# A change to a kernel

A Trainium2 kernel in raw Bass. Each change is traced through the code before it is run; then its result is given, and at the end why.

## The inputs

From the reference program:

~~~python
kernel_name = 'mk_macaron_d1_jaxref_r8_f149ac'
_drawn_inputs = setup_inputs
def setup_inputs(seed: int=0):
    np.random.seed(seed)
    _w = jnp.asarray
    def _L0_attn_setup():
        import jax, jax.numpy as jnp
        import numpy as np
        H = 512
        D = H // 4
        key = jax.random.key(seed)
        k1, k2, k3, k4, k5 = jax.random.split(key, 5)
        x = jax.random.normal(k1, (4, 512, H), dtype=jnp.float32)
        s_in = 1.0 / np.sqrt(H)
        Wqkv = jax.random.normal(k2, (H, 3 * D), dtype=jnp.float32) * s_in
        bqkv = jax.random.normal(k3, (3 * D,), dtype=jnp.float32) * 0.01
        Wo = jax.random.normal(k4, (D, H), dtype=jnp.float32) * (1.0 / np.sqrt(D))
        bo = jax.random.normal(k5, (H,), dtype=jnp.float32) * 0.01
        return {'x': x, 'Wqkv': Wqkv, 'bqkv': bqkv, 'Wo': Wo, 'bo': bo}
    _L0_attn_in = _L0_attn_setup()
    def _L0_ffn_setup():
        import jax, jax.numpy as jnp
        import numpy as np
        TOP_K = 2
        key = jax.random.key(seed)
        k0, k1, k2 = jax.random.split(key, 3)
        B, S, D, H, E = (4, 256, 512, 512, 8)
        sc = 1.0 / np.sqrt(D).astype(np.float32)
        x = jax.random.normal(k0, (B, S, D), dtype=jnp.float32)
        W_gate = jax.random.normal(k1, (D, E), dtype=jnp.float32) * sc
        b_gate = jnp.zeros((E,), dtype=jnp.float32)
        W_e = jax.random.normal(k2, (E, D, H), dtype=jnp.float32) * sc
        b_e = jnp.zeros((E, H), dtype=jnp.float32)
        return {'x': x, 'W_gate': W_gate, 'b_gate': b_gate, 'W_e': W_e, 'b_e': b_e}
    _L0_ffn_in = _L0_ffn_setup()
    _d = {'L0_attn_x': _L0_attn_in['x'], 'L0_attn_Wqkv': _L0_attn_in['Wqkv'], 'L0_attn_bqkv': _L0_attn_in['bqkv'], 'L0_attn_Wo': _L0_attn_in['Wo'], 'L0_attn_bo': _L0_attn_in['bo'], 'L0_ffn_W_gate': _L0_ffn_in['W_gate'], 'L0_ffn_b_gate': _L0_ffn_in['b_gate'], 'L0_ffn_W_e': _L0_ffn_in['W_e'], 'L0_ffn_b_e': _L0_ffn_in['b_e']}
    _x0 = _d['L0_attn_x']
    _d['L0_attn_x'] = jax.random.normal(jax.random.fold_in(jax.random.key(seed), 1), (4, 256, 512), dtype=_x0.dtype)
    del _x0
    return _d
def setup_inputs(seed=0):
    import zlib
    import numpy as np
    out = dict(_drawn_inputs(seed))
    spreads = {'L0_ffn_b_gate': (0.0, 0.1), 'L0_ffn_b_e': (0.0, 0.1)}
    factors = {'L0_attn_bqkv': 2.964, 'L0_attn_bo': 4.171}
    for name, (base, spread) in spreads.items():
        noise = np.random.default_rng([zlib.crc32(name.encode()), seed]).standard_normal(out[name].shape)
        drawn = base * np.exp(spread * noise) if base else spread * noise
        out[name] = jnp.asarray(drawn.astype(out[name].dtype))
    for name, factor in factors.items():
        out[name] = (out[name] * factor).astype(out[name].dtype)
    return out
~~~

## The kernel

This version passes the check below. Parts that the changes do not touch are left out, as marked.

~~~python
from contextlib import ExitStack
import concourse.bass as bass
from concourse import mybir
P = 128
ALU = mybir.AluOpType
ACT = mybir.ActivationFunctionType
F32 = mybir.dt.float32
F32R = mybir.dt.float32r
BF16 = mybir.dt.bfloat16
I32 = mybir.dt.int32
U32 = mybir.dt.uint32
AX_X = mybir.AxisListType.X
EPS = 1e-5
TOP_K = 2
def macaron_kernel(nc, x_in, w_qkv, b_qkv, w_o, b_o, w_gate, b_gate, w_e, b_e, out):
    B, S, H = x_in.shape
    E, _, HO = w_e.shape
    D = w_o.shape[0]
    T = B * S
    NT = T // P
    NC = H // P
    TB = S // P
    J = NT * TOP_K
    JB = TB * TOP_K
    NS = T * TOP_K // P + E - 1
    WE = NC * H
# ... lines 27 to 32 stand in the diff
    out_rows = out.rearrange("b s h -> (b s) h")
    with ExitStack() as ctx:
        def sb(name, shape, dt=F32, at=ctx):
            return at.enter_context(nc.sbuf_tensor(name, shape, dt))
        def psum(name, shape):
            return ctx.enter_context(nc.psum_tensor(name, shape, F32))
        def sem(name):
            return ctx.enter_context(nc.semaphore(name))
        xn_dram = [nc.dram_tensor(f"xn_dram{f}", [T, H], F32, kind="Internal") for f in range(2)]
        z_dram = [nc.dram_tensor(f"z_dram{f}", [TOP_K * T, H], F32, kind="Internal") for f in range(2)]
        XN = 4
        XG = 3
        YB = 3
        ZB = 2
        MR = 8
        x = sb("x", [P, NT, H])
        whi = sb("whi", [P, E * WE], F32R)
        with ExitStack() as loading:
            raw = sb("raw", [P, E * WE], at=loading)
# ... lines 52 to 58 stand in the diff
        wg = sb("wg", [P, NC, E])
        bg = sb("bg", [E, 1])
        bv_bc = sb("bv_bc", [P, D])
# ... lines 62 to 64 left out
        var_eps = sb("var_eps", [P, MR])
        rstd = sb("rstd", [P, MR])
        neg_half = sb("neg_half", [P, TB])
# ... lines 68 to 73 stand in the diff
        ones = sb("ones", [P, P], BF16)
        iota_e = sb("iota_e", [P, E])
        iota_r = sb("iota_r", [P, P], BF16)
        iota_t = sb("iota_t", [P, NS])
        thresh = sb("thresh", [P, E, NT])
# ... lines 79 to 103 stand in the diff
        pinv = sb("pinv", [P, TB])
        with ExitStack() as shared:
            xn = sb("xn", [P, XN, H], at=shared)
# ... lines 107 to 119 stand in the diff
                v_ring = [sb(f"v{i}", [P, TB, D], at=part) for i in range(2)]
                prob = sb("prob", [P, TB, S], at=part)
                pt = sb("pt", [P, TB, S], at=part)
                ot = prob[:, 0, :]
                z_rows = sb("z_rows", [P, ZB, TOP_K, H], at=part)
        with ExitStack() as shared:
            xg = sb("xg", [P, XG, H], at=shared)
            xt_hi = sb("xt_hi", [P, 2, H], F32R, at=shared)
# ... lines 128 to 139 stand in the diff
        v_ps = psum("v_ps", [P, 512])
        sp_ps = psum("sp_ps", [P, 512])
        g_ps = psum("g_ps", [P, 512])
        rk_ps = psum("rk_ps", [P, 512])
        y_ps = [y0_ps, qk_ps]
# ... lines 145 to 147 left out
        rank = rk_ps[:, 0:(NT + 1) * E].rearrange("p (t e) -> p t e", e=E)
        list_ps = g_ps[:, 0:2 * NS].rearrange("p (a t) -> p a t", a=2)
        PE_CONSTS = 3
        CONSTS = 12 + YB
# ... lines 152 to 157 left out
        const_made = sem("const_made")
# ... lines 159 to 169 left out
        xn_stored = [sem(f"xn_stored{s}") for s in range(NT)]
        tp_full = sem("tp_full")
# ... lines 172 to 181 left out
        row_made = sem("row_made")
        row_hot_made = sem("row_hot_made")
# ... lines 184 to 186 left out
        sent_made = sem("sent_made")
        gathered = [sem(f"gathered{s}") for s in range(XG)]
        xt_made = sem("xt_made")
        exp_done = sem("exp_done")
# ... lines 191 to 197 stand in the diff
        bo_added = sem("bo_added")
        qk_done = sem("qk_done")
        qk_copied = sem("qk_copied")
# ... lines 201 to 207 left out
        ot_done = sem("ot_done")
# ... lines 209 to 214 left out
        tp_uses = [u for b in range(B) for u in of("g0", b)] + [("exp0", t) for t in range(NS)]
        tp_uses += of("att", 0)
        norms = [u for b in range(B) for u in of("g0", b)] + of("att", 0) + of("att", 1)
        for b in range(B):
            tp_uses += (of("att", b + 1) if b + 1 < B else []) + (of("g1", b - 1) if b else [])
            norms += (of("g1", b - 1) if b else []) + (of("att", b + 2) if b + 2 < B else [])
        norms += of("g1", B - 1)
        tp_uses += of("g1", B - 1) + [("exp1", t) for t in range(NS)]
        use_no = {u: n for n, u in enumerate(tp_uses)}
        norm_no = {u: n for n, u in enumerate(norms)}
        def xn_slot(n):
            return n if n < NT else n % XN
        def xn_at(n):
            s = xn_slot(n)
            return xn[:, s, :] if s < XN else xn_more[:, s - XN, :]
        def last_in_slot(n):
# ... lines 231 to 237 stand in the diff
        WARM_ATT = 14
        AHEAD = 5
        DVE_HALVES = [1, 3, 5, 7, 12, 13, 14, 15]
# ... lines 241 to 244 left out
        def split_lo(eng, n, done):
            eng.wait_ge(hi_made, n + 1)
            eng.tensor_tensor(half(wlo, n), half(raw, n), half(whi, n).bitcast(F32),
                              ALU.subtract).then_inc(done, 1)
        HEAD, STEP = 2, 6
        LOOPS = (NS - 1 - HEAD) // STEP
        REST = HEAD + LOOPS * STEP
        def slot_uses(ring, s):
            return sum(1 for t in range(NS) if t % ring == s)
        block = ctx.enter_context(nc.Block())
        @block.sync
        def _(sp):
            for b in range(B):
                sp.dma_start(x[:, TB * b:TB * (b + 1), :],
                             x_rows[b * S:(b + 1) * S, :].rearrange("(t p) h -> p t h", p=P)
                             ).then_inc(x_in_sem[b], 16)
            for n in range(2 * E):
                if n >= AHEAD:
                    sp.wait_ge(hi_made, n - AHEAD + 1)
                rows = w_e[n // 2].rearrange("(c p) h -> p c h", p=P)
                sp.dma_start(half(raw, n).rearrange("p (c h) -> p c h", h=H),
                             rows[:, NC // 2 * (n % 2):NC // 2 * (n % 2 + 1), :]
                             ).then_inc(raw_in[n], 16)
            sp.wait_ge(gathered[XG - 1], 16)
            sp.dma_start(wqkv[:], w_qkv.rearrange("(c p) n -> p c n", p=P)).then_inc(att_in, 16)
            sp.dma_start(wo[:], w_o).then_inc(att_in, 16)
            sp.dma_start(bqk[:], b_qkv[0:2 * D].rearrange("(j d) -> d j", j=2),
# ... lines 272 to 305 stand in the diff
            for s in range(YB):
                sp.wait_ge(scattered[s], 16 * 2 * slot_uses(YB, s))
            sp.wait_ge(out_stored, 16 * NT)
        @block.gpsimd
        def _(pool):
            steps = [0]
            def link(ins):
                steps[0] += 1
                ins.then_inc(const_step, 1)
                pool.wait_ge(const_step, steps[0])
            pool.memset(ones_row[:], 1.0).then_inc(const_made, 1)
            link(pool.memset(ident[:], 0.0))
            pool.affine_select(out=ident[:], in_=ident[:], compare_op=ALU.not_equal, fill=1.0, base=0,
                               pattern=[[-1, P]], channel_multiplier=1).then_inc(const_made, 1)
            link(pool.memset(ones[:], 1.0))
            pool.affine_select(out=before[:], in_=ones[:], compare_op=ALU.is_gt, fill=0.0, base=0,
                               pattern=[[1, P]], channel_multiplier=-1).then_inc(const_made, 1)
            pool.memset(neg_half[:], -0.5).then_inc(const_made, 1)
            pool.iota(iota_e[:], pattern=[[1, E]], base=0, channel_multiplier=0,
                      allow_small_or_imprecise_dtypes=True).then_inc(const_made, 1)
            pool.iota(iota_r[:], pattern=[[1, P]], base=0, channel_multiplier=0,
                      allow_small_or_imprecise_dtypes=True).then_inc(const_made, 1)
            pool.iota(iota_t[:], pattern=[[1, NS]], base=0, channel_multiplier=0,
                      allow_small_or_imprecise_dtypes=True).then_inc(const_made, 1)
            pool.iota(thresh[:], pattern=[[0, E], [P, NT]], base=0, channel_multiplier=0,
                      allow_small_or_imprecise_dtypes=True).then_inc(const_made, 1)
            pool.iota(part_id[:], pattern=[[0, 1]], base=0, channel_multiplier=1,
                      allow_small_or_imprecise_dtypes=True).then_inc(const_made, 1)
            pool.iota(place_id[:].rearrange("p (t k) -> p t k", k=TOP_K), pattern=[[P, NT], [T, TOP_K]],
                      base=-NO_PAIR, channel_multiplier=0,
# ... lines 336 to 342 stand in the diff
            def deviations(kind, b):
                n = norm_no[(kind, TB * b)]
                s = n % MR
# ... lines 346 to 350 left out
            def gather(f, t):
                if t >= XG:
                    pool.wait_ge(tp_full, use_no[(f"exp{f}", t - XG)] + 1)
                pool.indirect_dma_start(
                    out=xg[:, t % XG, :], out_offset=None, in_=xn_dram[f][:, :],
                    in_offset=bass.IndirectOffsetOnAxis(ap=tok[:, t:t + 1], axis=0)
                ).then_inc(gathered[t % XG], 16)
            def scatter(f, t):
                pool.wait_ge(yrow_made, f * NS + t + 1)
                pool.indirect_dma_start(
                    out=z_dram[f][:, :], out_offset=bass.IndirectOffsetOnAxis(ap=place[:, t:t + 1], axis=0),
                    in_=yrow[:, t % YB, :], in_offset=None, bounds_check=TOP_K * T - 1, oob_is_err=False
                ).then_inc(scattered[t % YB], 16)
            def experts(f):
                pool.wait_ge(tok_made, f + 1)
                for s in range(NT):
                    pool.wait_ge(xn_stored[s], 16 * stores_from(s, len(norms) if f else NT))
                for t in range(XG + 1):
                    gather(f, t)
                for t in range(NS):
# ... lines 371 to 382 stand in the diff
                    pool.wait_ge(xn_made, norm_no[("att", i)] + 1)
# ... lines 384 to 390 stand in the diff
            for n in POOL_HALVES:
                split_lo(pool, n, lo_made_pool)
            experts(0)
# ... lines 394 to 396 left out
            add_bo(0)
            add_bo(1)
# ... lines 399 to 405 stand in the diff
                    deviations("att", b + 2)
# ... lines 407 to 414 stand in the diff
            act.dma_start(wg[:], w_gate.rearrange("(c p) e -> p c e", p=P)).then_inc(gate_in, 16)
            act.dma_start(bg[:], b_gate.rearrange("(e a) -> e a", a=1),
# ... lines 417 to 425 left out
            def copy_gate(f, b):
                for i in range(TB * b, TB * (b + 1)):
# ... lines 428 to 431 left out
                    act.wait_ge(tp_full, n + 1)
                    act.activation(xt_gate[:, :, (i % TB) * P:(i % TB + 1) * P],
                                   tp_ps[n % 2][:].rearrange("p (c t) -> p c t", c=NC),
                                   ACT.Copy).then_inc(tp_copied, 1)
            def copy_logits(f, b):
# ... lines 437 to 440 left out
                act.activation(logit_t[:], gate_ps, ACT.Identity, bias=bg[:]).then_inc(gate_copied, 1)
            def copy_att(b):
                for i in range(TB * b, TB * (b + 1)):
# ... lines 444 to 446 left out
                    act.wait_ge(tp_full, n + 1)
                    act.activation(xt_att[:, :, (i % TB) * P:(i % TB + 1) * P],
                                   tp_ps[n % 2][:].rearrange("p (c t) -> p c t", c=NC),
# ... lines 450 to 454 left out
            def experts(f):
                n0 = use_no[(f"exp{f}", 0)]
                def hi_rows(t, full, done):
                    act.wait_ge(tp_full, full)
                    if done is not None:
                        act.wait_ge(exp_done, done)
# ... lines 461 to 477 stand in the diff
                with act.Fori(1, LOOPS) as r:
# ... lines 479 to 485 stand in the diff
                act.wait_ge(qk_done, b + 1)
                if b:
                    act.wait_ge(score_done, b)
                for j in range(2):
                    act.activation(qk[:, j, :], qk_ps[:, j * S:(j + 1) * S], ACT.Identity,
                                   bias=bqk[:, j:j + 1]).then_inc(qk_copied, 1)
            def softmax(b):
# ... lines 493 to 496 left out
                for q in range(TB):
                    act.activation(prob[:, q, :], sp_ps[:, q * S:(q + 1) * S], ACT.Exp,
                                   bias=nmax[:, q:q + 1], scale=SCALE,
# ... lines 500 to 513 left out
            for e in BE_ACT:
                act.wait_ge(be_done, e + 1)
                act.activation(be_bc[:, e * H:(e + 1) * H], be_ps[e % len(be_ps)][:], ACT.Copy
# ... lines 517 to 521 left out
            for b in range(B):
                if b + 1 < B:
                    copy_att(b + 1)
                if b == 0:
                    for s in range(YB):
                        act.wait_ge(scattered[s], 16 * slot_uses(YB, s))
# ... lines 528 to 547 left out
        def _(pe):
            def warm_up(n, bank=rk_ps):
                for _ in range(n):
                    pe.matmul(bank[:], ones[:], ones[:].unsqueeze(1).broadcast_to([P, 4, P]),
                              start=True, stop=True)
            def broadcast_be(e):
                if e >= len(be_ps):
                    pe.wait_ge(be_copied, e - len(be_ps) + 1)
                pe.matmul(be_ps[e % len(be_ps)][:], ones_row[:], be_bc[0:1, e * H:(e + 1) * H],
                          start=True, stop=True).then_inc(be_done, 1)
            def transpose_xn(kind, b):
                for i in range(TB * b, TB * (b + 1)):
# ... lines 560 to 566 left out
                    for c in range(NC):
                        last = pe.transpose(tp_ps[n % 2][:, c * P:(c + 1) * P],
                                            xn_at(m)[:, c * P:(c + 1) * P], ident[:])
                    last.then_inc(tp_full, 1)
            exp_uses = {n: int(kind[-1]) * NS + t for n, (kind, t) in enumerate(tp_uses) if kind[:3] == "exp"}
            def gate(f, b):
# ... lines 573 to 575 left out
                for c in range(NC):
                    last = pe.matmul(gate_ps, wg[:, c, :], xt_gate[:, c, :],
                                     start=(c == 0), stop=(c == NC - 1))
# ... lines 579 to 584 left out
            def count(f, b):
# ... lines 586 to 588 left out
                elif f:
                    pe.wait_ge(rank_read, B + 1)
                for i in range(TB * b, TB * (b + 1)):
                    for k in range(TOP_K):
                        pe.matmul(rank[:, i, :], before[:], onehot[:, i, k, :],
                                  start=(i == 0 and k == 0), stop=False, skip_group_check=True)
                        rest = onehot[:, i, k, :].unsqueeze(1).broadcast_to([P, NT - i, E])
                        last = pe.matmul(rank[:, i + 1:NT + 1, :], ones[:], rest,
                                         start=False, stop=(i == NT - 1 and k == TOP_K - 1),
                                         skip_group_check=True)
                last.then_inc(rank_done, 1)
            def token_list(f):
                pe.wait_ge(mark_made, 2 * (f + 1))
                for j in range(J):
                    if j % JB == 0:
                        pe.wait_ge(row_hot_made, (f * J + j) // JB + 1)
                    last = pe.matmul(list_ps, row_hot[:, j, :], mark[:, :, j, :],
                                     start=(j == 0), stop=(j == J - 1))
                last.then_inc(list_done, 1)
                warm_up(WARM[f])
            def experts(f):
                n0 = use_no[(f"exp{f}", 0)]
                def transposes(t, landed, free_sem, free):
                    pe.wait_ge(gathered[t % XG], landed)
                    pe.wait_ge(free_sem, free)
                    for c in range(NC):
                        last = pe.transpose(tp_ps[(n0 + t) % 2][:, c * P:(c + 1) * P],
                                            xg[:, t % XG, c * P:(c + 1) * P], ident[:])
                    last.then_inc(tp_full, 1)
                def product(t, tile_no, copied, made, read):
                    e = pe.value_load(eid[0:1, bass.ds(tile_no, 1)], min_val=0, max_val=E - 1)
                    pe.wait_ge(tp_copied, copied)
# ... lines 621 to 633 stand in the diff
                    return 16 * (f * slot_uses(XG, t % XG) + t // XG + 1)
                def tile(t):
                    if t + 1 < NS:
                        if t:
# ... lines 638 to 644 stand in the diff
                    warm_up(WARM_SPLIT)
                    pe.wait_ge(lo_made_dve, len(DVE_HALVES))
# ... lines 647 to 651 left out
                with pe.Fori(0, LOOPS) as r:
                    for j in range(STEP):
                        t = HEAD + j
# ... lines 655 to 661 stand in the diff
                pe.wait_ge(tp_copied, use_no[("att", TB * (b + 1) - 1)] + 1)
# ... lines 663 to 669 stand in the diff
                    for c in range(NC):
                        last = pe.matmul(qk_ps[:, j * S:(j + 1) * S], wqkv[:, c, j * D:(j + 1) * D],
                                         xt_att[:, c, :], start=(c == 0), stop=(c == NC - 1))
                last.then_inc(qk_done, 1)
            def project_v(b):
                if b:
                    pe.wait_ge(v_made, b)
                for i in range(TB):
                    for c in range(NC):
                        last = pe.matmul(v_ps[:, i * D:(i + 1) * D], xt_att[:, c, i * P:(i + 1) * P],
                                         wqkv[:, c, 2 * D:3 * D], start=(c == 0), stop=(c == NC - 1))
# ... lines 681 to 703 left out
            def project_out(b):
# ... lines 705 to 708 left out
                for q in range(TB):
                    pe.matmul(y_ps[q][:], ot[:, q * P:(q + 1) * P], wo[:], start=True, stop=True
                              ).then_inc(wo_done, 1)
            pe.wait_ge(const_made, PE_CONSTS)
# ... lines 713 to 715 left out
            for _ in range(2):
# ... lines 717 to 733 left out
            pe.wait_ge(z_first[0][0], 16)
# ... lines 735 to 770 left out
        def _(dve):
            steps = [0]
            def step(ins):
                steps[0] += 1
                ins.then_inc(dve_step, 1)
                return steps[0]
            def link(ins):
                dve.wait_ge(dve_step, step(ins))
            def copy_be(e):
                dve.wait_ge(be_done, e + 1)
                dve.tensor_copy(be_bc[:, e * H:(e + 1) * H], be_ps[e % len(be_ps)][:]).then_inc(be_copied, 1)
            def moments(kind, b):
                n = norm_no[(kind, TB * b)]
                s = n % MR
# ... lines 785 to 791 stand in the diff
                    dve.wait_ge(dve_step, read[i])
                    last = step(dve.bn_aggr(mv[:, s + i, :], stats[:, s + i, :]))
# ... lines 794 to 796 left out
                dve.tensor_scalar(var_eps[:, s:s + TB], mv[:, s:s + TB, 1], EPS, None,
                                  ALU.add).then_inc(var_made, 1)
            def normalise(kind, b):
                for i in range(TB * b, TB * (b + 1)):
                    n = norm_no[(kind, i)]
                    s = n % MR
                    if last_in_slot(n) is not None:
                        dve.wait_ge(tp_full, use_no[norms[last_in_slot(n)]] + 1)
# ... lines 805 to 809 left out
            def choose(f, b):
                m = f * B + b
                dve.wait_ge(logit_done, m + 1)
                tops = [step(dve.max(top[:, i, :], logit_ps[:, i, :])) for i in range(TB)]
                for i in range(TB):
                    dve.wait_ge(dve_step, tops[i])
                    last = dve.max_index(topi[:, i, :], top[:, i, :], logit_ps[:, i, :])
                    if i + 1 < TB:
# ... lines 818 to 826 stand in the diff
            def pick_rank(f, b):
                tiles = slice(TB * b, TB * (b + 1))
                dve.wait_ge(rank_done, f * B + b + 1)
                dve.tensor_tensor(picked[:, tiles], onehot[:, tiles],
                                  rank[:, tiles, :].unsqueeze(2).broadcast_to([P, TB, TOP_K, E]),
                                  ALU.mult).then_inc(rank_read, 1)
            def sum_rank(b):
                tiles = slice(TB * b, TB * (b + 1))
                return dve.tensor_reduce(rank_f[:, pair_columns(b)],
                                         picked[:, tiles].rearrange("p t k e -> p (t k) e"), AX_X, ALU.add)
            def rank_to_int(b):
                return dve.tensor_copy(rank_u[:, pair_columns(b)], rank_f[:, pair_columns(b)])
# ... lines 839 to 844 left out
            def split_rank(f, b):
                pick_rank(f, b)
                dve.wait_ge(rank_read, f * (B + 1) + b + 1)
                link(sum_rank(b))
                link(rank_to_int(b))
                rank_row(b).then_inc(row_made, 1)
                step(rank_tile(b))
            def row_hots(f, b):
                dve.wait_ge(row_made, f * B + b + 1)
                dve.tensor_tensor(row_hot[:, pair_columns(b), :],
                                  iota_r[:].unsqueeze(1).broadcast_to([P, JB, P]),
                                  slot_r[:, pair_columns(b)].unsqueeze(2).broadcast_to([P, JB, P]),
                                  ALU.is_equal).then_inc(row_hot_made, 1)
            def tile_experts(f):
                link(dve.tensor_tensor(passed[:], iota_t[0:1, :].unsqueeze(2).broadcast_to([1, NS, E]),
                                       incl[0:1, :].unsqueeze(1).broadcast_to([1, NS, E]), ALU.is_ge))
# ... lines 861 to 868 stand in the diff
                    dve.tensor_scalar(sent[:], sent_f[:], 16.0, None, ALU.mult).then_inc(sent_made, 1)
                else:
                    link(dve.tensor_scalar(sent_f[:], sent_f[:], 16.0, None, ALU.mult))
                    dve.tensor_tensor(sent[:], sent_f[:], sent_all[:], ALU.add).then_inc(sent_made, 1)
            def route(f, halves_left):
                pick_rank(f, B - 1)
                dve.tensor_tensor(above[:], rank[:, NT, :].unsqueeze(2).broadcast_to([P, E, NT]),
                                  thresh[:], ALU.is_gt).then_inc(rank_read, 1)
                dve.wait_ge(rank_read, (f + 1) * (B + 1))
                rank_step = step(sum_rank(B - 1))
                tile_step = step(dve.tensor_reduce(ntile[:], above[:], AX_X, ALU.add))
                dve.wait_ge(dve_step, rank_step)
                rank_step = step(rank_to_int(B - 1))
                dve.wait_ge(dve_step, tile_step)
                tile_step = step(dve.tensor_tensor_scan(incl[:], ntile[:], zeros_e[:], 0.0, ALU.add, ALU.add))
# ... lines 884 to 886 left out
                tile_step = step(dve.tensor_tensor(excl[:], incl[:], ntile[:], ALU.subtract))
                rank_step = step(rank_tile(B - 1))
                dve.wait_ge(dve_step, tile_step)
                link(dve.tensor_tensor(picked[:], onehot[:], excl[:].unsqueeze(1).unsqueeze(1)
                                       .broadcast_to([P, NT, TOP_K, E]), ALU.mult))
                link(dve.tensor_reduce(start_t[:], picked[:].rearrange("p t k e -> p (t k) e"), AX_X, ALU.add))
                link(dve.tensor_tensor(slot_t[:], start_t[:], rank_t[:], ALU.add))
                dve.tensor_tensor(in_tile[:], iota_t[:].unsqueeze(1).broadcast_to([P, J, NS]),
                                  slot_t[:].unsqueeze(2).broadcast_to([P, J, NS]), ALU.is_equal
                                  ).then_inc(in_tile_made, 1)
                dve.wait_ge(in_tile_made, f + 1)
                dve.tensor_tensor(mark[:, 1, :, :], in_tile[:],
                                  place_id[:].unsqueeze(2).broadcast_to([P, J, NS]),
# ... lines 900 to 904 left out
                link(dve.tensor_scalar(place_lo[:], list_ps[:, 0, :], float(NO_PAIR), None, ALU.add))
                link(dve.tensor_tensor(place[:], list_ps[:, 1, :], place_lo[:], ALU.add))
                dve.tensor_single_scalar(tok[:], place[:], T - 1, ALU.bitwise_and).then_inc(tok_made, 1)
# ... lines 908 to 912 left out
            def experts(f):
                n0 = use_no[(f"exp{f}", 0)]
                def lo_rows(t, copied):
                    dve.wait_ge(tp_copied, copied)
                    dve.tensor_tensor(xt_lo[:, t % 2, :], tp_ps[(n0 + t) % 2][:],
                                      xt_hi[:, t % 2, :].bitcast(F32), ALU.subtract).then_inc(xt_made, 1)
                def bias(t, tile_no, done, used):
                    e = dve.value_load(eid[0:1, bass.ds(tile_no, 1)], min_val=0, max_val=E - 1)
                    dve.wait_ge(exp_done, done)
                    if used is not None:
                        dve.wait_ge(yrow_made, used)
                    dve.tensor_tensor(ypre[:, t % 2, :], y_ps[t % 2][:],
                                      be_bc[:, bass.ds(e * H, H)], ALU.add).then_inc(ypre_made, 1)
# ... lines 926 to 932 stand in the diff
                    tile(t)
                with dve.Fori(0, LOOPS) as r:
                    for j in range(STEP):
                        t = HEAD + j
                        lo_rows(t + 1, r * STEP + (n0 + t + 2))
# ... lines 938 to 963 stand in the diff
                if b >= 2:
                    dve.wait_ge(ot_done, b - 1)
                dve.tensor_tensor(v_ring[b % 2][:], v_ps[:, 0:TB * D].rearrange("p (t d) -> p t d", t=TB),
                                  bv_bc[:].unsqueeze(1).broadcast_to([P, TB, D]), ALU.add
# ... lines 968 to 975 left out
            for _ in range(2):
                copy_be(biases.pop(0))
            dve.wait_ge(const_made, CONSTS)
            todo = list(DVE_HALVES)
            split_lo(dve, todo.pop(0), lo_made_dve)
            for b in range(B):
# ... lines 982 to 986 left out
                    split_lo(dve, todo.pop(0), lo_made_dve)
                if b:
# ... lines 989 to 994 stand in the diff
            moments("att", 1)
            normalise("att", 1)
            dve.wait_ge(att_in, 16 * ATT_LOADS)
            for s in range(YB):
                dve.wait_ge(scattered[s], 16 * slot_uses(YB, s))
            add_bv(0)
            for b in range(B):
# ... lines 1002 to 1004 left out
                link(dve.tensor_reduce(smax[:], sp_ps[:].rearrange("p (q k) -> p q k", q=TB), AX_X, ALU.max))
# ... lines 1006 to 1025 left out
                link(dve.reciprocal(pinv[:], psumrow[:]))
                for q in range(TB):
# ... lines 1028 to 1030 left out
                    dve.scalar_tensor_tensor(out=x[:, i, :], in0=y_ps[q][:], scalar=pinv[:, q:q + 1],
                                             in1=x[:, i, :], op0=ALU.mult, op1=ALU.add).then_inc(x_att, 1)
# ... lines 1033 to 1037 left out
            row_hots(1, B - 3)
            split_rank(1, B - 2)
            row_hots(1, B - 2)
# ... lines 1041 to 1048 stand in the diff
    import numpy as _np
    import concourse.bacc as _bacc
    from concourse import mybir as _mybir
# ... lines 1052 to 1064 left out
~~~

## The check

Each version is built for the chip and then run in the instruction-level simulator with its race detector on. The run must end, and the outputs must be finite and agree with the reference within bounds. A version can fail by a data race, a semaphore race, a deadlock, NaN or inf, wrong values, a read of memory that it has not written, or a refusal by the build. The simulator fills memory that was never written with NaN and refuses most reads of bytes that still belong to an earlier tile. The race detector takes semaphore waits and drains, with what follows from them, as order. Queue order serves between TensorE's matmuls and transposes, except in the row-tile case below; on another engine it does not order a compute instruction's write after an earlier compute instruction's read, whatever the distance. It also counts as data races, when nothing orders them, two engines on one PSUM bank and 32-partition quadrant, reads included; two matmuls from different row tiles of one tiling mode into one bank and quadrant; and two Pool instructions in which different Q7 cores both read or both write the same 16 partitions, the cores being counted from each operand's start partition. A wait on an engine's compute instruction covers its earlier compute instructions. Most reads of SBUF or PSUM bytes last written under another tensor's name are refused, padding included.

## Change 1, to the kernel above

~~~diff
--- before.py
+++ after.py
@@ -27,6 +27,8 @@
     SCALE = float(D) ** -0.5
     HALF_MEAN = 0.5 / TOP_K
     NO_PAIR = 2 * TOP_K * T
+    NB = 2
+    NY = NS - NB
     assert S == 2 * P and D == P and HO == H and H == 512 and NT <= 8 and NT % 2 == 0
     assert T & (T - 1) == 0
     x_rows = x_in.rearrange("b s h -> (b s) h")
@@ -52,7 +54,7 @@
         wlo = sb("wlo", [P, E * WE], F32R)
         be_bc = sb("be_bc", [P, E * H])
         with ExitStack() as end:
-            z_mid = sb("z_mid", [P, 2, TOP_K, H], at=end)
+            z_low = sb("z_low", [P, 2 * TOP_K, H], at=end)
         wqkv = sb("wqkv", [P, NC, 3 * D])
         wo = sb("wo", [P, H])
         bo_bc = sb("bo_bc", [P, H])
@@ -68,6 +70,7 @@
         logit_t = sb("logit_t", [E, S])
         top = sb("top", [P, TB, 8])
         topi = sb("topi", [P, TB, 8], U32)
+        chosen = sb("chosen", [P, TB, TOP_K], U32)
         onehot = sb("onehot", [P, NT, TOP_K, E], BF16)
         ident = sb("ident", [P, P])
         before = sb("before", [P, P], BF16)
@@ -79,25 +82,22 @@
         part_id = sb("part_id", [P, 1])
         place_id = sb("place_id", [P, J])
         zeros_e = sb("zeros_e", [P, E])
+        ones_row = sb("ones_row", [1, P])
         ntile = sb("ntile", [P, E])
         incl = sb("incl", [P, E])
         excl = sb("excl", [P, E])
-        rank_f = sb("rank_f", [P, J])
         rank_u = sb("rank_u", [P, J], U32)
         slot_r = sb("slot_r", [P, J], U32)
         rank_t = sb("rank_t", [P, J], U32)
-        start_t = sb("start_t", [P, J])
-        slot_t = sb("slot_t", [P, J])
-        place_lo = sb("place_lo", [P, NS])
         place = sb("place", [P, NS], U32)
         tok = sb("tok", [P, NS], U32)
         eid_f = sb("eid_f", [1, NS])
         eid = sb("eid", [1, NS], I32)
         slot_tiles = sb("slot_tiles", [1, YB, -(-NS // YB)])
-        used = sb("used", [1, YB, -(-NS // YB)])
-        sent_all = sb("sent_all", [1, YB])
-        sent_f = sb("sent_f", [1, YB])
-        sent = sb("sent", [1, YB], I32)
+        used = sb("used", [1, TOP_K * YB, -(-NS // YB)])
+        sent_all = sb("sent_all", [1, TOP_K * YB])
+        sent_f = sb("sent_f", [1, TOP_K * YB])
+        sent = sb("sent", [1, TOP_K * YB], I32)
         nmax = sb("nmax", [P, TB])
         smax = sb("smax", [P, TB])
         psumrow = sb("psumrow", [P, TB])
@@ -107,13 +107,16 @@
             xt_gate = sb("xt_gate", [P, NC, S], at=shared)
             with ExitStack() as part:
                 xn_more = sb("xn_more", [P, NT - XN, H], at=part)
-                ones_row = sb("ones_row", [1, P], at=part)
                 in_tile = sb("in_tile", [P, J, NS], at=part)
                 mark = sb("mark", [P, 2, J, NS], BF16, at=part)
                 above = sb("above", [P, E, NT], at=part)
                 passed = sb("passed", [1, NS, E], at=part)
                 row_hot = sb("row_hot", [P, J, P], BF16, at=part)
                 picked = sb("picked", [P, NT, TOP_K, E], at=part)
+                place_lo = sb("place_lo", [P, NS], at=part)
+                rank_f = sb("rank_f", [P, J], at=part)
+                slot_t = sb("slot_t", [P, J], at=part)
+                start_t = sb("start_t", [P, J], at=part)
             with ExitStack() as part:
                 xt_att = sb("xt_att", [P, NC, S], at=part)
                 qk = sb("qk", [P, 2, S], at=part)
@@ -128,12 +131,17 @@
             xt_lo = sb("xt_lo", [P, 2, H], F32R, at=shared)
             ypre = sb("ypre", [P, 2, H], at=shared)
             yrow = sb("yrow", [P, YB, H], at=shared)
-        with ExitStack() as shared:
-            z_last = sb("z_last", [P, NT - 2 - ZB, TOP_K, H], at=shared)
-        def z_slot(f, i):
-            if f == 0 or i < ZB:
-                return z_rows[:, i % ZB, :, :]
-            return z_mid[:, i - ZB, :, :] if i < ZB + 2 else z_last[:, i - ZB - 2, :, :]
+        def z_slot(i):
+            return z_rows[:, i % ZB, :, :]
+        def z_lower(i):
+            rows = z_rows[:].rearrange("p i k h -> p (i k) h")
+            return rows[:, i:i + 2, :] if i < 2 * ZB else z_low[:, i - 2 * ZB:i - 2 * ZB + 2, :]
+        def z_upper(i):
+            if i < XG:
+                return xg[:, i, :]
+            if i < XG + 2:
+                return ypre[:, i - XG, :]
+            return z_lower((i - XG - 2) // 2 * 2)[:, (i - XG - 2) % 2, :]
         tp_ps = [psum(f"tp_ps{i}", [P, 512]) for i in range(2)]
         y0_ps = psum("y0_ps", [P, 512])
         qk_ps = psum("qk_ps", [P, 512])
@@ -191,7 +199,11 @@
         ypre_made = sem("ypre_made")
         yrow_made = sem("yrow_made")
         scattered = [sem(f"scattered{s}") for s in range(YB)]
-        z_in = [[sem(f"z_loaded{f}_{s}") for s in range((ZB, NT)[f])] for f in range(2)]
+        z_in = [sem(f"z_loaded{s}") for s in range(ZB)]
+        z_lower_in = [sem(f"z_lower_loaded{i}") for i in range(NT // 2)]
+        z_upper_in = [sem(f"z_upper_loaded{i}") for i in range(NT)]
+        lower_added = sem("lower_added")
+        bias_added = sem("bias_added")
         z_first = [[sem(f"z_first{i}_{k}") for k in range(TOP_K)] for i in range(TB)]
         z_summed = sem("z_summed")
         x_ffn = sem("x_ffn")
@@ -231,7 +243,6 @@
             return next((m for m in range(n - 1, -1, -1) if xn_slot(m) == xn_slot(n)), None)
         def stores_from(s, upto):
             return sum(1 for n in range(upto) if xn_slot(n) == s and norms[n][0] != "att")
-        SUM_END = [3, 5, 7]
         MARK_AT = 13
         WARM = [14, 10]
         WARM_SPLIT = 6
@@ -272,34 +283,35 @@
                          allow_slow_non_contiguous=True).then_inc(att_in, 16)
             sp.dma_start(bv_bc[:], b_qkv[2 * D:3 * D].partition_broadcast(P)).then_inc(att_in, 16)
             sp.dma_start(bo_bc[:], b_o.partition_broadcast(P)).then_inc(att_in, 16)
-            def wait_scatters(f):
-                sp.wait_ge(sent_made, f + 1)
-                counts = [sp.value_load(sent[0:1, s:s + 1], min_val=16 * (T * TOP_K // P // YB),
+            def wait_scatters(f, k):
+                if k == 0:
+                    sp.wait_ge(sent_made, f + 1)
+                least = (T if k == 0 else T * TOP_K) // P // YB
+                counts = [sp.value_load(sent[0:1, k * YB + s:k * YB + s + 1], min_val=16 * least,
                                         max_val=16 * 2 * NS) for s in range(YB)]
                 for s in range(YB):
                     sp.wait_ge(scattered[s], counts[s])
-            def load_z(f, i):
-                ring = (ZB, NT)[f]
-                if f == 0 and i >= ZB:
-                    sp.wait_ge(x_ffn, i - ZB + 1)
-                if f and i == ZB + 2:
-                    sp.wait_ge(tp_full, len(tp_uses))
-                if f and i == ZB + 3:
-                    sp.wait_ge(exp_done, 2 * NS)
-                    sp.wait_ge(yrow_made, 2 * NS)
-                if f == 0 and i < TB:
-                    for k in range(TOP_K):
-                        sp.dma_start(z_slot(f, i)[:, k, :],
-                                     z_dram[f].rearrange("(k t p) h -> k t p h", k=TOP_K, p=P)[k, i]
-                                     ).then_inc(z_first[i][k], 16)
-                    return
-                sp.dma_start(z_slot(f, i),
-                             z_dram[f].rearrange("(k t p) h -> t p k h", k=TOP_K, p=P)[i]
-                             ).then_inc(z_in[f][i % ring], 16)
-            for f in range(2):
-                wait_scatters(f)
-                for i in range(NT):
-                    load_z(f, i)
+            def z_half(f, k):
+                return z_dram[f].rearrange("(k t p) h -> k p t h", k=TOP_K, p=P)[k]
+            for k in range(TOP_K):
+                wait_scatters(0, k)
+                for i in range(TB):
+                    sp.dma_start(z_slot(i)[:, k, :], z_half(0, k)[:, i, :]).then_inc(z_first[i][k], 16)
+            for i in range(TB, NT):
+                sp.wait_ge(x_ffn, i - ZB + 1)
+                sp.dma_start(z_slot(i), z_dram[0].rearrange("(k t p) h -> t p k h", k=TOP_K, p=P)[i]
+                             ).then_inc(z_in[i % ZB], 16)
+            wait_scatters(1, 0)
+            for i in range(0, NT, 2):
+                sp.dma_start(z_lower(i), z_half(1, 0)[:, i:i + 2, :]).then_inc(z_lower_in[i // 2], 16)
+            wait_scatters(1, 1)
+            sp.wait_ge(tp_full, len(tp_uses))
+            for i in range(NT):
+                if i == XG:
+                    sp.wait_ge(yrow_made, NS + NY)
+                if i >= XG + 2:
+                    sp.wait_ge(lower_added, (i - XG - 2) // 2 + 1)
+                sp.dma_start(z_upper(i), z_half(1, 1)[:, i, :]).then_inc(z_upper_in[i], 16)
             for i in range(NT):
                 sp.wait_ge(x_ffn, NT + i + 1)
                 sp.dma_start(out_rows[i * P:(i + 1) * P, :], x[:, i, :]).then_inc(out_stored, 16)
@@ -336,7 +348,8 @@
                       allow_small_or_imprecise_dtypes=True).then_inc(const_made, 1)
             pool.memset(zeros_e[:], 0.0).then_inc(const_made, 1)
             for s in range(YB):
-                pool.memset(sent_all[:, s:s + 1], 16.0 * slot_uses(YB, s)).then_inc(const_made, 1)
+                pool.memset(sent_all[:].rearrange("p (k s) -> p k s", k=TOP_K)[:, :, s:s + 1],
+                            16.0 * slot_uses(YB, s)).then_inc(const_made, 1)
             pool.iota(slot_tiles[:], pattern=[[1, YB], [YB, -(-NS // YB)]], base=0, channel_multiplier=0,
                       allow_small_or_imprecise_dtypes=True).then_inc(const_made, 1)
             pool.wait_ge(const_made, CONSTS)
@@ -371,12 +384,9 @@
                     if t + XG + 1 < NS:
                         gather(f, t + XG + 1)
                     scatter(f, t)
-            def sum_z(f, i):
-                if f:
-                    pool.wait_ge(z_in[1][i], 16)
-                else:
-                    pool.wait_ge(z_in[0][i % ZB], 16 * (i // ZB))
-                z = z_slot(f, i)
+            def sum_z(i):
+                pool.wait_ge(z_in[i % ZB], 16 * (i // ZB))
+                z = z_slot(i)
                 pool.tensor_tensor(z[:, 0, :], z[:, 0, :], z[:, 1, :], ALU.add).then_inc(z_summed, 1)
             def add_bo(b):
                 for i in range(TB * b, TB * (b + 1)):
@@ -384,7 +394,7 @@
                     pool.tensor_tensor(x[:, i, :], x[:, i, :], bo_bc[:], ALU.add).then_inc(bo_added, 1)
             def attention_input(b):
                 for i in range(TB * b, TB * (b + 1)):
-                    sum_z(0, i)
+                    sum_z(i)
                 deviations("att", b)
             for b in range(B):
                 deviations("g0", b)
@@ -399,7 +409,7 @@
             for b in range(B):
                 if b + 2 < B:
                     for i in range(TB * (b + 2), TB * (b + 3)):
-                        sum_z(0, i)
+                        sum_z(i)
                 if b:
                     deviations("g1", b - 1)
                 if b + 2 < B:
@@ -407,8 +417,6 @@
                     add_bo(b + 2)
             deviations("g1", B - 1)
             experts(1)
-            for i in SUM_END:
-                sum_z(1, i)
         @block.scalar
         def _(act):
             act.dma_start(be_bc[0:1, :], b_e.rearrange("(a e) h -> a (e h)", a=1)).then_inc(be_in, 16)
@@ -461,17 +469,20 @@
                     act.activation(xt_hi[:, t % 2, :], tp_ps[(n0 + t) % 2][:], ACT.Copy
                                    ).then_inc(tp_copied, 1)
                 def relu(t, made, sent):
-                    act.wait_ge(ypre_made, made)
+                    if t < NY:
+                        act.wait_ge(ypre_made, made)
+                    else:
+                        act.wait_ge(exp_done, f * NS + t + 1)
                     if sent is not None:
                         act.wait_ge(scattered[t % YB], sent)
-                    act.activation(yrow[:, t % YB, :], ypre[:, t % 2, :], ACT.Relu,
+                    act.activation(yrow[:, t % YB, :], ypre[:, t % 2, :] if t < NY else y_ps[t % 2][:], ACT.Relu,
                                    scale=HALF_MEAN).then_inc(yrow_made, 1)
                 def sent(t):
                     return 16 * (f * slot_uses(YB, t % YB) + t // YB)
                 def tile(t):
                     if t + 1 < NS:
                         hi_rows(t + 1, n0 + t + 2, f * NS + t or None)
-                    relu(t, f * NS + t + 1, sent(t) or None)
+                    relu(t, f * NY + t + 1, sent(t) or None)
                 hi_rows(0, n0 + 1, None)
                 for t in range(HEAD + STEP):
                     tile(t)
@@ -479,7 +490,7 @@
                     for j in range(STEP):
                         t = HEAD + j
                         hi_rows(t + 1, r * STEP + (n0 + t + 2), r * STEP + (f * NS + t))
-                        relu(t, r * STEP + (f * NS + t + 1), r * (16 * STEP // YB) + sent(t))
+                        relu(t, r * STEP + (f * NY + t + 1), r * (16 * STEP // YB) + sent(t))
                 for t in range(REST, NS):
                     tile(t)
             def copy_qk(b):
@@ -621,13 +632,17 @@
                     if read is not None:
                         pe.wait_ge(ypre_made, read)
                     n = 0
+                    if t >= NY:
+                        pe.matmul(y_ps[t % 2][:], ones_row[:], be_bc[0:1, bass.ds(e * H, H)],
+                                  start=True, stop=False)
+                        n = 1
                     for rows, w in ((xt_hi, whi), (xt_hi, wlo), (xt_lo, whi)):
                         if rows is xt_lo:
                             pe.wait_ge(xt_made, made)
                         for c in range(NC):
                             last = pe.matmul(y_ps[t % 2][:], rows[:, t % 2, c * P:(c + 1) * P],
                                              w[:, bass.ds(e * WE + c * H, H)],
-                                             start=(n == 0), stop=(n == 3 * NC - 1))
+                                             start=(n == 0), stop=(rows is xt_lo and c == NC - 1))
                             n += 1
                     last.then_inc(exp_done, 1)
                 def landed(t):
@@ -638,7 +653,7 @@
                             transposes(t + 1, landed(t + 1), xt_made, f * NS + t)
                         else:
                             transposes(t + 1, landed(t + 1), tp_copied, n0)
-                    product(t, t, n0 + t + 1, f * NS + t + 1, f * NS + t - 1 if f or t >= 2 else None)
+                    product(t, t, n0 + t + 1, f * NS + t + 1, f * NY + t - 1 if f or t >= 2 else None)
                 transposes(0, landed(0), tp_copied, n0 - 1)
                 pe.wait_ge(eid_made, f + 1)
                 if f == 0:
@@ -655,7 +670,7 @@
                         transposes(t + 1, r * (16 * STEP // XG) + landed(t + 1), xt_made,
                                    r * STEP + (f * NS + t))
                         product(t, r * STEP + t, r * STEP + (n0 + t + 1), r * STEP + (f * NS + t + 1),
-                                r * STEP + (f * NS + t - 1))
+                                r * STEP + (f * NY + t - 1))
                 for t in range(REST, NS):
                     tile(t)
             def project_qk(b):
@@ -663,7 +678,7 @@
                 if b:
                     pe.wait_ge(qk_copied, 2 * b)
                 else:
-                    pe.wait_ge(ypre_made, NS)
+                    pe.wait_ge(yrow_made, NS)
                 if b >= 2:
                     pe.wait_ge(x_att, TB * (b - 1))
                 for j in range(2):
@@ -785,7 +800,7 @@
                 read = []
                 for i in range(TB):
                     if (kind, b) == ("att", 0):
-                        add_z(0, i)
+                        add_z(i)
                         dve.wait_ge(x_ffn, i + 1)
                     read.append(step(dve.bn_stats(stats[:, s + i, :], x[:, TB * b + i, :])))
                 for i in range(TB):
@@ -818,9 +833,11 @@
                         step(last)
                 last.then_inc(logit_read, 1)
                 dve.wait_ge(logit_read, m + 1)
+                step(dve.tensor_tensor(chosen[:, :, 0:1], topi[:, :, 0:1], topi[:, :, 1:2], ALU.min))
+                link(dve.tensor_tensor(chosen[:, :, 1:2], topi[:, :, 0:1], topi[:, :, 1:2], ALU.max))
                 dve.tensor_tensor(onehot[:, TB * b:TB * (b + 1), :, :],
                                   iota_e[:].unsqueeze(1).unsqueeze(1).broadcast_to([P, TB, TOP_K, E]),
-                                  topi[:, :, 0:TOP_K].unsqueeze(3).broadcast_to([P, TB, TOP_K, E]),
+                                  chosen[:].unsqueeze(3).broadcast_to([P, TB, TOP_K, E]),
                                   ALU.is_equal).then_inc(onehot_made, 1)
             def pair_columns(b):
                 return slice(JB * b, JB * (b + 1))
@@ -861,8 +878,11 @@
                 link(dve.tensor_reduce(eid_f[:], passed[:], AX_X, ALU.add))
                 dve.tensor_scalar(eid[:], eid_f[:], float(E - 1), None, ALU.min).then_inc(eid_made, 1)
             def count_sent(f):
-                link(dve.tensor_tensor(used[:], slot_tiles[:],
-                                       incl[0:1, E - 1:E].unsqueeze(2).broadcast_to([1, YB, -(-NS // YB)]),
+                n = -(-NS // YB)
+                link(dve.tensor_tensor(used[:].rearrange("p (k s) n -> p k (s n)", k=TOP_K),
+                                       slot_tiles[:].rearrange("p s n -> p (s n)").unsqueeze(1)
+                                       .broadcast_to([1, TOP_K, YB * n]),
+                                       incl[0:1, E - 2:E].unsqueeze(2).broadcast_to([1, TOP_K, YB * n]),
                                        ALU.is_lt))
                 link(dve.tensor_reduce(sent_f[:], used[:], AX_X, ALU.add))
                 if f == 0:
@@ -926,7 +946,8 @@
                 def tile(t):
                     if t + 1 < NS:
                         lo_rows(t + 1, n0 + t + 2)
-                    bias(t, t, f * NS + t + 1, f * NS + t - 1 if f or t >= 2 else None)
+                    if t < NY:
+                        bias(t, t, f * NS + t + 1, f * NS + t - 1 if f or t >= 2 else None)
                 dve.wait_ge(eid_made, f + 1)
                 lo_rows(0, n0 + 1)
                 for t in range(HEAD):
@@ -938,26 +959,16 @@
                         bias(t, r * STEP + t, r * STEP + (f * NS + t + 1), r * STEP + (f * NS + t - 1))
                 for t in range(REST, NS):
                     tile(t)
-            def add_z(f, i):
-                if f == 0 and i < TB:
-                    for k in range(TOP_K):
-                        dve.wait_ge(z_first[i][k], 16)
-                        done = dve.tensor_tensor(x[:, i, :], x[:, i, :], z_slot(0, i)[:, k, :], ALU.add)
-                        if k + 1 < TOP_K:
-                            link(done)
-                    done.then_inc(x_ffn, 1)
-                elif f == 0 or i in SUM_END:
-                    dve.wait_ge(z_summed, NT - TB + SUM_END.index(i) + 1 if f else i - TB + 1)
-                    dve.tensor_tensor(x[:, i, :], x[:, i, :], z_slot(f, i)[:, 0, :], ALU.add
-                                      ).then_inc(x_ffn, 1)
+            def add_z(i):
+                if i < TB:
+                    dve.wait_ge(z_first[i][1], 16)
+                    dve.tensor_tensor(x[:, i, :], x[:, i, :], z_slot(i)[:, 1, :], ALU.add).then_inc(x_ffn, 1)
                 else:
-                    dve.wait_ge(z_in[1][i], 16)
-                    link(dve.tensor_tensor(x[:, i, :], x[:, i, :], z_slot(1, i)[:, 0, :], ALU.add))
-                    dve.tensor_tensor(x[:, i, :], x[:, i, :], z_slot(1, i)[:, 1, :], ALU.add
-                                      ).then_inc(x_ffn, 1)
+                    dve.wait_ge(z_summed, i - TB + 1)
+                    dve.tensor_tensor(x[:, i, :], x[:, i, :], z_slot(i)[:, 0, :], ALU.add).then_inc(x_ffn, 1)
             def add_z_batch(b):
                 for i in range(TB * b, TB * (b + 1)):
-                    add_z(0, i)
+                    add_z(i)
                 dve.wait_ge(x_ffn, TB * (b + 1))
             def add_bv(b):
                 dve.wait_ge(v_done, b + 1)
@@ -989,6 +1000,9 @@
                     row_hots(0, b - 1)
             route(0, todo)
             experts(0)
+            for i in range(TB):
+                dve.wait_ge(z_first[i][0], 16)
+                link(dve.tensor_tensor(x[:, i, :], x[:, i, :], z_slot(i)[:, 0, :], ALU.add))
             moments("att", 0)
             normalise("att", 0)
             add_z_batch(1)
@@ -1041,8 +1055,13 @@
             choose(1, B - 1)
             route(1, [])
             experts(1)
+            for i in range(0, NT, 2):
+                dve.wait_ge(z_lower_in[i // 2], 16)
+                dve.tensor_tensor(x[:, i:i + 2, :], x[:, i:i + 2, :], z_lower(i), ALU.add).then_inc(lower_added, 1)
             for i in range(NT):
-                add_z(1, i)
+                dve.wait_ge(lower_added, i // 2 + 1)
+                dve.wait_ge(z_upper_in[i], 16)
+                dve.tensor_tensor(x[:, i, :], x[:, i, :], z_upper(i), ALU.add).then_inc(x_ffn, 1)
 _INS = ['L0_attn_x', 'L0_attn_Wqkv', 'L0_attn_bqkv', 'L0_attn_Wo', 'L0_attn_bo',
         'L0_ffn_W_gate', 'L0_ffn_b_gate', 'L0_ffn_W_e', 'L0_ffn_b_e']
 def kernel(**inputs):
~~~

### Trace

**Step 1. Hunks, in order.**
- NB=2 and NY=21 are added, with NS=23, NT=8, TB=2, J=16.
- `z_mid` becomes `z_low`, also 8192 B, under `wqkv`/`wo`.
- `chosen` is new. `ones_row` becomes permanent. `place_lo`, `rank_f`, `slot_t` and `start_t` move into the routing `part`. `used` and the `sent*` buffers double.
- `z_last` goes. `z_lower`/`z_upper` map onto `z_rows`, `z_low`, `xg` and `ypre`.
- Semaphores `z_lower_in`, `z_upper_in`, `lower_added` and `bias_added` are added.
- SP waits for scatters per half k, and the z loads are rewritten.
- Pool: `sent_all` gets two copies, and the final sums go.
- ACT: relu of tiles 21 and 22 reads `y_ps`. Counts use NY.
- PE: a K=1 bias matmul opens tiles 21 and 22. `project_qk(0)` waits on `yrow_made`.
- DVE: `choose` sorts, `count_sent` covers two halves, bias skips tiles 21 and 22, and the x additions are split.

**Step 2. Space.** Large buffers: x 16384, whi 65536, wlo 65536 (over raw), be_bc 16384, wqkv 6144, wo 2048, bo_bc 2048 = 174080. Small ones come to about 5724, taking the hidden lines as bqk 8, stats 192 and mv 64. The shared area is xn 8192 + xt_gate 4096 + xt_att 4096 + qk 2048 + v 2048 + prob 2048 + pt 2048 + z_rows 8192 = 32768. The sum is 212572. Rounding each small tensor up to 32 B adds about 260, giving 212832. The limit is 224−16 KiB, about 208 KiB. It fits with hardly any room to spare, with three hidden sizes assumed.

**Step 3. Overlays.** The expert set is xg 0–6144, xt_hi to 10240, xt_lo to 14336, ypre to 18432, yrow to 24576. `z_rows` starts at 24576, so early z loads touch none of it. In the routing part, `row_hot` now starts at 24416, `picked` at 28512, and the moved four follow from 29024, inside `z_rows`. Could `rank_f` hit a live z tile? It is written by `sum_rank`, after `picked`. `picked` already shared row 2 of `z_rows` (slot 1, tile 7), and its new bytes in row 1 (tile 6) are consumed earlier than tile 7. Each moved buffer is written and read within one routing sequence; `rank_to_int` reads only `pair_columns(b)`. A z load follows at least one scatter of its f (at least 2 tiles per slot), and Pool scatters only after `tok_made`, which is after the `place_lo` read.

**Step 4. Sorted choice.** Two distinct experts give min ≤ 6 at k=0. Thus lower-half rows lie only in tiles below incl[6]. `chosen[:, :, 1:2]` is linked, which also covers the step before it. Is overwriting `chosen` while the previous onehot reads it a hazard? `dve.wait_ge(logit_read, m + 1)` waits for a later DVE instruction and covers that read. Rank sums both k, so the order changes no count.

**Step 5. `count_sent`.** The shapes are `used` [1,2,24], `slot_tiles` [1,1→2,24], incl[6:8] [1,2,1→24]. The reduce gives [1,6], indexed k*YB+s. For f=1, 16·slot_uses is added in both halves through `sent_all`. The minima hold: 8 tiles give 3,3,2, so at least 2; 16 give 6,5,5, so at least 5. The Pool memsets still number YB, so CONSTS is intact.

**Step 6. Partial counts.** Can two scatters fill one semaphore? relu(t+3) waits 16·(t//3+1) on that slot, so scatter t has landed before t+3 is issued. A count of 16c means the first c.

**Step 7. DRAM.** SP reads z_dram's lower half while expert 7's scatters may run. Those write only rows ≥ T. The scatter's `out` names the whole tensor. The earlier version already read while empty trailing tiles' scatters could be outstanding, which suggests that actual rows are tracked. A risk remains if whole tensors are compared.

**Step 8. Tiles 21 and 22.** PE product(21) waits ypre_made 20, after bias(19) read bank 1. Product(22) waits 21, after bias(20) read bank 0. relu(21) waits exp_done 22 and reads bank 1 while PE writes bank 0. For f=1, t=2, PE waits 21+1=22, the first bias of that pass. relu(0) waits 22. The loop covers tiles 2..19, all below 21, so no traced body needs the other branch.

**Step 9. Bias matmul.** `ones_row` [1,128] and `be_bc[0:1, …]` [1,512] are both fp32 and give [128,512] in one bank. start=True, then n=1 keeps the rest start=False, and the last xt_lo matmul stops. After `copy_be`, row 0 of `be_bc` holds the same bias. Its DVE and ACT writers precede increments that PE waits on (`ypre_made`, `tp_copied`). `broadcast_be` uses the same operand form. K=1 starts at row 0 in another tiling mode than K=128, so no pair of row tiles of one mode meets. Relu with scale is as before.

**Step 10. Lost exp_done wait.** DVE now waits only for exp_done 21. Does `normalise("att", 1)` overwrite xt_hi[0] (6144–8192, xn slot 3) before product(22) reads it? Pool's scatter(22) waits yrow_made 23. ACT's relu(22) waits exp_done 23. Pool's deviations follow, and normalise needs their `rstd`; its wait is in a left-out line. `project_qk(0)` waits yrow_made 23, covering both ACT reads of the banks. PE now passes z_first[0][0] early, and which bank the following warm-up uses is left out.

**Step 11. f=0 additions.** k=0 is added first and linked, then z_first[i][1] and x_ffn. SP's load of tile 2 waits x_ffn 1, after both reads of slot 0. z_in counts: tile 2 is 16, tile 7 is 48 (tiles 3, 5, 7). SP loads the k=1 counts before those DMAs, so DVE rewrites `sent` for f=1 later.

**Step 12. f=1 additions.**
- z_lower(0) and (2) are rows 0–1 and 2–3 of `z_rows`; (4) and (6) are `z_low`. `z_low` covers wqkv+wo exactly, and their last readers precede `route(1, [])`.
- z_upper 0–2 use `xg` after the final tp_full.
- 3 and 4 use `ypre` after yrow_made 44, which is relu(20), the last ypre reader.
- 5 and 6 reuse z_lower(0) after lower_added 1; 7 reuses row 2 after 2.
- DVE issues every lower addition before waiting for an upper load, so no cycle forms. It waits lower_added i//2+1 before rereading x. x_ffn reaches 16 for SP's stores.

**Step 13. Weighing.** No fault follows from the printed lines. The riskiest access is the lower-half read beside expert 7's scatters, closed by `chosen`'s min with `incl[0:1, E - 2:E]`. Smaller doubts are the thin space margin and the hidden waits. A pass is forecast.

Verdict before the run: it passes the check (chance of passing: 80 in 100).

### Result

The version failed with a data race.

~~~text
RaceCondition: Single-core race (core 0)
WRITE(row_hot) without proper synchronization with prior op READ(pt) which is PE instruction #694, but this WRITE is only synchronized with PE instructions through #688.
Prior Instruction I-2463 :  PE Matmult out=[dt.float32@sp_ps_set:[[512, 128], [1, 256]]] in=[dt.float32@pt_set+256:[[512, 128], [1, 256]], dt.float32@v1_set+128:[[256, 128], [1, 128]]] start_tensor_calc=False stop_tensor_calc=True tile_size=(128, 128) tile_position=(0, 0)  update:S[ot_done]++1
Current Instruction I-4051 : DVE TensorTensor wait:S[row_made]>=5 out=[dt.bfloat16@row_hot_set:[[2048, 128], [1, 512]]] in=[dt.bfloat16@iota_r_set:[[128, 128], [0, 4], [1, 128]], dt.uint32@slot_r_set:[[16, 128], [1, 4], [0, 128]]] op=AluOpType.is_equal  update:S[row_hot_made]++1
~~~

## Trying a fix

The DVE write is `row_hots(1, 0)`: its `row_made` wait of 5 is 1·4+0+1. The reader is PE #694, taking `pt[:, 1, :]` for `sp_ps` and raising `ot_done`; DVE's waits reach only #688. `pt` occupies 22528–24576 of the shared area. Moving `ones_row` out of the routing part lowers everything after `xn_more` by 512 B, so `row_hot` starts at 24416 instead of 24928 and its first columns cover `pt`'s last 160 B. A repair must put the early-written `row_hot` at or past 24576. `place_lo`, `slot_t` and `start_t`, at least 220 B, are written only in `route`, as `passed` is, so they can precede it. `rank_f` is written early by `split_rank` and stays behind. Layout cures this without delaying routing behind the attention product.

~~~diff
--- before.py
+++ after.py
@@ -112,10 +112,10 @@
                 above = sb("above", [P, E, NT], at=part)
                 passed = sb("passed", [1, NS, E], at=part)
+                place_lo = sb("place_lo", [P, NS], at=part)
+                slot_t = sb("slot_t", [P, J], at=part)
+                start_t = sb("start_t", [P, J], at=part)
                 row_hot = sb("row_hot", [P, J, P], BF16, at=part)
                 picked = sb("picked", [P, NT, TOP_K, E], at=part)
-                place_lo = sb("place_lo", [P, NS], at=part)
                 rank_f = sb("rank_f", [P, J], at=part)
-                slot_t = sb("slot_t", [P, J], at=part)
-                start_t = sb("start_t", [P, J], at=part)
             with ExitStack() as part:
                 xt_att = sb("xt_att", [P, NC, S], at=part)
~~~

With padding to 32 B, `row_hot` spans 24640–28736 and `picked` with `rank_f` follow inside row 2 of `z_rows`. Each `row_hot` batch meets the same `z_rows` rows as in the passing kernel, and nothing written early touches `pt`. The three moved buffers are written only after the last attention product. Totals and counts are unchanged. What remains is a hidden second fault in the final expert pass or the final split additions, which the first run never reached. Chance of passing: 84 in 100.

The patched version passed the check.

The pass confirms that lifting `row_hot` clear of `pt` removes the race, a cure that adds no wait and gives up nothing of the change; the patched version was not run on a chip. The forecast's "written only after the last attention product" is false as it stands: `route(0, todo)` writes `start_t` and `slot_t` before attention begins. That `place_lo` and `passed` are written only in `route` leans on left-out lines. The pass does not test each buffer's placement alone. The try's "must" is too strict: a wait that orders the early `row_hot` write after PE's last read of `pt` would also remove the race, at the price of the delay that the try avoids.

## Why change 1 failed

Two groups laid over the same bytes are safe only where their ranges are apart or the later group's first writes are ordered after the earlier group's last reads and writes of those bytes. The engines run independently unless a semaphore orders them, as the Trainium skill's architecture page states. Before the change distance alone gave the safety: `row_hot` began 352 B past the end of `pt`. A chip could therefore overwrite probabilities that PE has yet to read; not run.

The trace in hindsight. Step 3 went wrong. It recorded "`row_hot` now starts at 24416" beside "`z_rows` starts at 24576", then asked only whether `rank_f` could hit a live z tile. It never placed `prob` and `pt`, although step 2 had listed their sizes. Adding `xt_att`, `qk`, the two `v` tensors, `prob` and `pt` to the 12288 B before them ends `pt` at 24576, above the new start of `row_hot`.

The timing was partly printed. `row_hots(1, B - 3)`, which is batch 1, stands after the attention loop. The call `row_hots(1, 0)` is in left-out lines, presumably earlier. `row_hots` itself waits only for `row_made`, a DVE increment, and nothing in it waits for PE's last read of `pt`.

Step 3's claim that each moved buffer is written and read within one routing sequence is not the fault: in `split_rank`, `rank_to_int` reads the `rank_f` columns that `sum_rank` has just written. Step 13's "No fault follows from the printed lines" had no support: the printed sizes show an overlap that the trace never weighed, and no printed wait orders it. That the write comes early rests on the left-out call and on the message. The doubts in step 7 about whole-tensor comparison and in step 2 about space were not borne out: the patched version passed with both unchanged.

To carry over. When a tensor is added to, moved within, resized in or taken out of an overlaid group, recompute the start of every later tensor in that group and compare each with the other group's ranges in bytes. For each new overlap, find what orders the first writes of the group used later after the last reads and writes of the group used before it.
